# A change to a kernel

A Trainium2 kernel in raw Bass. Each change is traced through the code before it is run; then its result is given, and at the end why.

## The inputs

From the reference program:

~~~python
kernel_name = 'mk_conv_preact_d2_conv_nchw256_r2_c597e8'
~~~

The reference program's inputs, by name, type and shape:

~~~text
x: float32 [4, 128, 112, 112]
L0_conv_ln_gamma: float32 [128]
L0_conv_ln_beta: float32 [128]
L0_conv_w_qkv: float32 [384, 128]
L0_conv_b_qkv: float32 [384]
L0_conv_w_out: float32 [128, 128]
L0_conv_b_out: float32 [128]
L1_conv_Wqkv: float32 [128, 384]
L1_conv_bqkv: float32 [384]
L1_conv_dw_w: float32 [128, 1, 3, 3]
L1_conv_dw_b: float32 [128]
L1_conv_Wproj: float32 [128, 128]
L1_conv_bproj: float32 [128]
L1_conv_bn1_g: float32 [128]
L1_conv_bn1_b: float32 [128]
L1_conv_bn1_m: float32 [128]
L1_conv_bn1_v: float32 [128]
L1_conv_alpha1: float32 [1]
L1_conv_Wfc1: float32 [128, 1024]
L1_conv_bfc1: float32 [1024]
L1_conv_Wfc2: float32 [1024, 128]
L1_conv_bfc2: float32 [128]
L1_conv_bn2_g: float32 [128]
L1_conv_bn2_b: float32 [128]
L1_conv_bn2_m: float32 [128]
L1_conv_bn2_v: float32 [128]
L1_conv_alpha2: float32 [1]
~~~

## The kernel

This version passes the check below. Parts that the changes do not touch are left out, as marked.

~~~python
from contextlib import ExitStack
import numpy as np
import concourse.bass as bass
# ... lines 4 to 9 stand in the diff
P = 128
NIMG, C, H, W = 4, 128, 112, 112
HW = H * W
WIN, NH, HD = 8, 8, 16
STRIP_ROWS = WIN
STRIPS = H // STRIP_ROWS
STRIP = STRIP_ROWS * W
GROUP_PAIRS = (4, 3)
GROUP_FIRST = (0, 4)
GROUPS = 2 * STRIPS
QUADS = 4
VCOLS = 2 * (HD + 1)
BLOCK_ROWS = 4
BLOCK = BLOCK_ROWS * W
# ... lines 24 to 30 stand in the diff
GN_EPS, LN_EPS, BN_EPS = 1e-5, 1e-5, 1e-5
VEC = ["gamma", "beta", "bq", "bk", "bout", "dwb", "bproj", "g1", "b1", "m1", "v1", "a1", "bfc2",
       "g2", "b2", "m2", "v2", "a2", "mask_lo", "mask_hi", "bv", "blq"]
NVEC = len(VEC)
WMATS = ["wq", "wk", "wv", "wout", "lwq", "lwk", "lwv", "wproj"]
CMATS = ["ident", "gmat", "cmask", "bias_lk", "bias_lv"]
def build(nc, x_d, vec_d, fc1b_d, dw_d, wm_d, cm_d, w1_d, w2_d, sel_d, out_d):
    with ExitStack() as ctx:
        def sb(name, shape, dt=F32, stack=ctx):
            return stack.enter_context(nc.sbuf_tensor(name, shape, dt))
        def sem(name):
            return ctx.enter_context(nc.semaphore(name))
        ximg = sb("ximg", [P, HW])
        vec = sb("vec", [P, NVEC])
        fc1b = sb("fc1b", [P, NF])
# ... lines 46 to 55 stand in the diff
        par = sb("par", [P, 16])
        gstats = sb("gstats", [P, GROUPS, 6])
# ... lines 58 to 60 left out
        gcoef = sb("gcoef", [P, 4])
        ctxt = sb("ctxt", [P, P])
# ... lines 63 to 65 left out
        def v(name, n=1):
            k = VEC.index(name)
            return vec[:, k:k + n]
        def wmat(name):
            return wm[:, WMATS.index(name), :]
        def cmat(name):
            return cm[:, CMATS.index(name), :]
        PAR = ["bq_s", "bk_lo", "bk_hi", "s1", "B1", "cb", "s2", "B2", "r1", "r2"]
        def par_(name):
            k = PAR.index(name)
            return par[:, k:k + 1]
# ... lines 77 to 89 left out
        rden = sb("rden", [P, 2, 4, 8], F32, stack_b)
        oh = sb("oh", [P, 2, 512], F32, stack_b)
# ... lines 92 to 113 stand in the diff
        par_sq = sem("par_sq")
        par_chain = sem("par_chain")
        par_ready = sem("par_ready")
        cb_mm = sem("cb_mm")
        gst_ready = sem("gst_ready")
# ... lines 119 to 152 left out
        ot_ready = sem("ot_ready")
        out_mm = sem("out_mm")
# ... lines 155 to 176 stand in the diff
        y_ready = sem("y_ready")
        y_stored = [sem(f"y_stored{n}") for n in range(2)]
        NCONST = 8
        def windows(s, gg):
            w0, n = 2 * GROUP_FIRST[gg], 2 * GROUP_PAIRS[gg]
            a = ximg[:, bass.ds(s * STRIP, STRIP)]
# ... lines 183 to 186 left out
        def group_loop(eng, i, step, prologue, epilogue):
            prologue(i * GROUPS)
            def strip(s, g0):
                for gg in range(2):
                    def near(k, g=g0 + gg if g0 is not None else None):
                        return g is None or 0 <= g + k < GROUPS
                    step(i * GROUPS + s * 2 + gg, s, gg, near)
            strip(0, 0)
            with eng.Fori(1, STRIPS - 1) as s:
                strip(s, None)
# ... lines 197 to 238 stand in the diff
            for bb in range(2):
                sp.wait_ge(y_stored[bb], 16 * NIMG * STRIPS)
        @block.gpsimd
        def _(pool):
            g = nc.gpsimd
            g.memset(neghalf[:], -0.5).then_inc(ones_set, 1)
# ... lines 245 to 251 stand in the diff
            def gn_coef(n):
                pool.wait_ge(gvar_ready, n + 1)
                hold(pool)
                g.tensor_tensor(gcoef[:, 0:1], gdev[:, 1:2], neghalf[:, 0:1], ALU.pow).then_inc(grs_ready, 1)
                pool.wait_ge(grs_ready, n + 1)
                hold(pool)
# ... lines 258 to 270 left out
            def residual(G, s, gg):
# ... lines 272 to 274 left out
                g.tensor_tensor(xw, xw, by_window(ob[:, gg, :], gg), ALU.add).then_inc(x1_ready, 1)
            def step(G, s, gg, near):
                if near(-2):
                    residual(G - 2, s - 1, gg)
                if near(2):
                    ln_rstd(G + 2, gg)
            def epilogue(G0):
                for gg in range(2):
                    residual(G0 + GROUPS - 2 + gg, STRIPS - 1, gg)
# ... lines 284 to 300 stand in the diff
                act.wait_ge(xnt_mm, G + 1)
                a.activation(xn[:, gg, 0:n], bank[5][:, 0:n], ACT.Identity, bias=v("beta"),
                             scale=v("gamma")).then_inc(xn_ready, 1)
            def qk_evac(G, gg):
                n = P * GROUP_PAIRS[gg]
                act.wait_ge(q_mm, G + 1)
                for j in range(QUADS):
                    r = slice(32 * j, 32 * j + 32)
                    m = a.activation(qbd[r, gg, 0:n // 64, j, :],
                                     bank[4][r, 0:n].rearrange("p (w q) -> p w q", q=64), ACT.Identity,
                                     bias=par_("bq_s")[r], scale=float(HD) ** -0.5)
# ... lines 312 to 314 left out
                a.activation(kx[:, gg, 0:n // 64, 0, :], kp, ACT.Identity, bias=par_("bk_lo"),
                             scale=v("mask_lo"))
                a.activation(kx[:, gg, 0:n // 64, 1, :], kp, ACT.Identity, bias=par_("bk_hi"),
                             scale=v("mask_hi")).then_inc(k_ready, 1)
# ... lines 319 to 325 left out
            def ot_evac(G, gg):
                n = P * GROUP_PAIRS[gg]
                act.wait_ge(ot_mm, G + 1)
                a.activation(ot[:, gg, 0:n], bank[4][:, 0:n], ACT.Identity, bias=v("bv")).then_inc(ot_ready, 1)
# ... lines 330 to 338 left out
            def step(G, s, gg, near):
                if near(-2):
                    act.wait_ge(lnrs_ready, G + 1)
                    ob_evac(G - 2, gg)
                if near(1):
                    qk_evac(G + 1, 1 - gg)
                exps(G, gg)
                if near(2):
                    xn_evac(G + 2, gg)
                if near(-1):
                    ot_evac(G - 1, 1 - gg)
            def epilogue(G0):
                act.wait_ge(x1_ready, G0 + GROUPS - 2)
                ob_evac(G0 + GROUPS - 2, 0)
                ot_evac(G0 + GROUPS - 1, 1)
# ... lines 354 to 397 stand in the diff
            d.tensor_tensor(par_("bk_lo"), v("bk"), v("mask_lo"), ALU.mult)
# ... lines 399 to 405 stand in the diff
                    d.memset(vx[64 * s:64 * s + 64, b, :, :, c:c + 1], 1.0)
            dve.wait_ge(par_chain, 2)
            d.tensor_tensor(par_("r1"), par_("r1"), v("g1"), ALU.mult)
            d.tensor_tensor(par_("r2"), par_("r2"), v("g2"), ALU.mult).then_inc(par_chain, 1)
            dve.wait_ge(par_chain, 3)
            d.tensor_tensor(par_("B1"), v("m1"), par_("r1"), ALU.mult)
            d.tensor_tensor(par_("B2"), v("m2"), par_("r2"), ALU.mult)
            d.tensor_tensor(par_("s1"), par_("r1"), v("a1"), ALU.add)
            d.tensor_tensor(par_("s2"), par_("r2"), v("a2"), ALU.add).then_inc(par_chain, 1)
            dve.wait_ge(par_chain, 4)
            d.tensor_tensor(par_("B1"), v("b1"), par_("B1"), ALU.subtract)
# ... lines 417 to 422 stand in the diff
                hold(dve)
                d.bn_aggr(mv[:], gstats[:]).then_inc(gmv_ready, 1)
# ... lines 425 to 427 left out
                d.tensor_tensor(gdev[:, 0:1], mv[:, 0:1], gmv[:, 0:1], ALU.subtract).then_inc(gdev1, 1)
                dve.wait_ge(gdev1, n * 2 + 2)
                d.tensor_tensor(gdev[:, 0:1], gdev[:, 0:1], gdev[:, 0:1], ALU.mult).then_inc(gdev_ready, 1)
                dve.wait_ge(gvar_mm, n + 1)
                d.scalar_tensor_tensor(gdev[:, 1:2], bank[7][:, 2:3], GN_EPS, gmv[:, 1:2], ALU.add,
                                       ALU.add).then_inc(gvar_ready, 1)
            def gn_apply(G, s, gg):
                d.tensor_scalar(by_window(xg[:, gg, :], gg), windows(s, gg), gcoef[:, 0:1],
                                gcoef[:, 1:2], ALU.mult, ALU.add).then_inc(xg_ready, 1)
# ... lines 437 to 454 left out
            def v_evac(G, gg):
                n = GROUP_PAIRS[gg]
                dve.wait_ge(v_mm, G + 1)
                for w2 in range(2):
                    for s in range(2):
                        src = bank[4][64 * w2:64 * w2 + 64, 0:P * n]\
                            .rearrange("p (t j s d) -> p t j s d", j=QUADS, s=2, d=HD)[:, :, :, s, :]
                        dst = vx[64 * s:64 * s + 64, gg, w2:2 * n:2, :, (HD + 1) * s:(HD + 1) * s + HD]
# ... lines 463 to 479 left out
            def normalise(G, gg, h):
# ... lines 481 to 483 left out
                d.reciprocal(rden[:, gg, 2 * h:2 * h + k, :], src[:, :, :, HD]).then_inc(rden_ready, 1)
                dve.wait_ge(rden_ready, G * 2 + 1 + h)
                r = rden[:, gg, 2 * h:2 * h + k, :].unsqueeze(3).to_broadcast([P, k, 8, HD])
                dst = oh[:, gg, 2 * P * h:2 * P * h + P * k].rearrange("p (t e c) -> p t e c", e=8, c=HD)
                d.tensor_tensor(dst, src[:, :, :, 0:HD], r, ALU.mult).then_inc(oh_ready, 1)
# ... lines 489 to 497 left out
            def strip_stats(s, G):
                dve.wait_ge(x1_ready, G)
                for h in range(2):
                    src = ximg[:, bass.ds(s * STRIP + h * BLOCK, BLOCK)]
                    m = d.bn_stats(gstats[:, bass.ds(s * 2 + h, 1), :].rearrange("p a c -> p (a c)"), src)
                return m
            def step(G, s, gg, near):
                if near(2):
                    gn_apply(G + 2, s + 1, gg)
                maxima(G, gg)
                if near(-1):
                    normalise(G - 1, 1 - gg, 0)
                mt_evac(G, gg)
                if near(-1):
                    normalise(G - 1, 1 - gg, 1)
                if near(2):
                    ln_stats(G + 2, gg)
                if near(1):
                    cast_qk(G + 1, 1 - gg)
                if near(2):
                    ln_norm(G + 2, gg)
                if near(1):
                    v_evac(G + 1, 1 - gg)
                if gg == 1 and near(-2):
                    strip_stats(s - 1, G - 1)
            def epilogue(G0):
# ... lines 524 to 536 stand in the diff
                group_loop(dve, i, step, prologue, epilogue)
# ... lines 538 to 603 stand in the diff
                mm(bank[7][:, 0:2], cmat("gmat"), mv[:], start=True, stop=True).then_inc(gmean_mm, 1)
                pe.wait_ge(gdev_ready, n + 1)
                mm(bank[7][:, 2:3], cmat("gmat"), gdev[:, 0:1], start=True, stop=True).then_inc(gvar_mm, 1)
            def ln_transpose(G, gg):
                pe.wait_ge(xg_ready, G + 1)
                for t in range(GROUP_PAIRS[gg]):
                    m = tr(bank[5][:, P * t:P * t + P], xg[:, gg, P * t:P * t + P], cmat("ident"))
# ... lines 611 to 616 left out
            def project_q(G, gg):
                n = P * GROUP_PAIRS[gg]
                pe.wait_ge(xn_ready, G + 1)
                mm(bank[4][:, 0:n], wmat("wq"), xn[:, gg, 0:n], start=True, stop=True).then_inc(q_mm, 1)
            def project_k(G, gg):
                n = P * GROUP_PAIRS[gg]
                mm(bank[5][:, 0:n], wmat("wk"), xn[:, gg, 0:n], start=True, stop=True).then_inc(k_mm, 1)
# ... lines 624 to 663 left out
            def out_project(G, gg):
                n = P * GROUP_PAIRS[gg]
                pe.wait_ge(ot_ready, G + 1)
                mm(bank[5][:, 0:n], wmat("wout"), ot[:, gg, 0:n], start=True, stop=True).then_inc(out_mm, 1)
# ... lines 668 to 676 left out
            def step(G, s, gg, near):
                ng = 1 - gg
                if near(-1):
                    pe.wait_ge(prob_ready, G)
                score_rows(G, gg)
                if near(1):
                    pe.wait_ge(xn_ready, G + 2)
                if near(-2):
                    out_project(G - 2, gg)
                if near(1):
                    if not near(-2):
                        pe.wait_ge(v_ready, G + 1)
                    project_q(G + 1, ng)
                    if near(-2):
                        pe.wait_ge(ob_ready, G - 1)
                    project_k(G + 1, ng)
                if near(-1):
                    pe.wait_ge(prob_ready, G)
                    pe.wait_ge(v_ready, G)
                    if near(-2):
                        pe.wait_ge(oh_ready, G * 2 - 2)
                    attend(G - 1, ng, 0)
                if near(1):
                    pe.wait_ge(q_ready, G + 2)
                else:
                    pe.wait_ge(ot_ready, G - 1)
                transpose_maxima(G, gg)
                if near(-1):
                    attend(G - 1, ng, 1)
                if near(2):
                    pe.wait_ge(k_ready, G + 2)
                    ln_transpose(G + 2, gg)
                pe.wait_ge(mt_ready, G + 1)
                score_cols(G, gg, 0)
                if near(1):
                    project_v(G + 1, ng)
                score_cols(G, gg, 1)
                if near(2):
                    ln_back(G + 2, gg)
                if near(-1):
                    if near(1):
                        pe.wait_ge(v_ready, G + 2)
                    out_transpose(G - 1, ng)
# ... lines 720 to 728 left out
            with pe.Fori(0, NIMG) as i:
                group_norm(i * 2)
# ... lines 731 to 813 stand in the diff
    eye = np.eye(P, dtype=np.float32)
# ... lines 815 to 817 left out
    cmask = (head[:, None] == head[None, :]).astype(np.float32) * np.float32(HD ** -0.5)
# ... lines 819 to 823 left out
def kernel(**inputs):
# ... lines 825 to 827 left out
    eye, gmat, cmask, sel, mask_lo, mask_hi = _constants()
# ... lines 829 to 870 left out
~~~

## The check

Each version is built for the chip and then run in the instruction-level simulator with its race detector on. The run must end, and the outputs must be finite and agree with the reference within bounds. A version can fail by a data race, a semaphore race, a deadlock, NaN or inf, wrong values, a read of memory that it has not written, or a refusal by the build. The simulator fills memory that was never written with NaN and refuses most reads of bytes that still belong to an earlier tile. The race detector takes semaphore waits and drains, with what follows from them, as order. Queue order serves between TensorE's matmuls and transposes, except in the row-tile case below; on another engine it does not order a compute instruction's write after an earlier compute instruction's read, whatever the distance. It also counts as data races, when nothing orders them, two engines on one PSUM bank and 32-partition quadrant, reads included; two matmuls from different row tiles of one tiling mode into one bank and quadrant; and two Pool instructions in which different Q7 cores both read or both write the same 16 partitions, the cores being counted from each operand's start partition. A wait on an engine's compute instruction covers its earlier compute instructions. Most reads of SBUF or PSUM bytes last written under another tensor's name are refused, padding included.

## Change 1, to the kernel above

~~~diff
--- before.py
+++ after.py
@@ -4,6 +4,7 @@
 from concourse import mybir
 F32 = mybir.dt.float32
 BF16 = mybir.dt.bfloat16
+F32R = mybir.dt.float32r
 ALU = mybir.AluOpType
 ACT = mybir.ActivationFunctionType
 AX = mybir.AxisListType
@@ -24,7 +25,12 @@
 BLOCKS = H // BLOCK_ROWS
 CM = 1024
 NF = CM // P
+QUADS_D = BLOCKS // 4
+Q_AT = 3
+FC2_LAG = 4
+CTX_LAG = 2
 QW = W + 2
+RING = 4 * BLOCK_ROWS + 2
 KV_TILES = STRIP // P
 KV_CHUNKS = ((0, 2), (2, 2), (4, 2), (6, 1))
 TAPS = [(dy, dx) for dy in range(3) for dx in range(3)]
@@ -46,10 +52,12 @@
         dw = sb("dw", [P, 9])
         wm = sb("wm", [P, len(WMATS), P])
         cm = sb("cm", [P, len(CMATS), P])
-        w1 = sb("w1", [P, CM])
-        w2 = sb("w2", [P, NF, P])
+        w1s = [sb(f"w1_{n}", [P, CM], F32R) for n in ("hi", "lo")]
+        w2s = [sb(f"w2_{n}", [P, NF, P], F32R) for n in ("hi", "lo")]
+        lws = [sb(f"lw_{n}", [P, 3, P], F32R) for n in ("hi", "lo")]
+        mtaps = [sb(f"mtap_{n}", [P, 9, P], F32R) for n in ("hi", "lo")]
+        qring = [sb(f"qring_{n}", [P, RING, QW], F32R) for n in ("hi", "lo")]
         wp9 = sb("wp9", [P, 9, P])
-        mtap = sb("mtap", [P, 9, P])
         ident16 = sb("ident16", [P, P], BF16)
         sel16 = sb("sel16", [32, 16, P], BF16)
         neghalf = sb("neghalf", [P, 4])
@@ -92,22 +100,35 @@
         ot = sb("ot", [P, 2, 512], F32, stack_b)
         ob = sb("ob", [P, 2, 512], F32, stack_b)
         stack_b.close()
-        stack_c = ctx.enter_context(ExitStack())
-        qimg = sb("qimg", [P, (H + 2) * QW], F32, stack_c)
-        tst = sb("tst", [P, 2, STRIP], F32, stack_c)
-        kv = sb("kv", [P, 2, 2, 2, P], F32, stack_c)
-        krel = sb("krel", [P, 2, 2, P], F32, stack_c)
-        tb = sb("tb", [P, BLOCK], F32, stack_c)
-        zb = sb("zb", [P, BLOCK], F32, stack_c)
-        t1 = sb("t1", [P, 2, BLOCK], F32, stack_c)
-        hb = sb("hb", [P, NF, BLOCK], F32, stack_c)
-        sel_f = hb[0:32, :, :].rearrange("p a b -> p (a b)")[:, 0:16 * P]
-        z2 = sb("z2", [P, BLOCK], F32, stack_c)
-        z3 = sb("z3", [P, BLOCK], F32, stack_c)
-        yb = sb("yb", [P, 2, BLOCK], F32, stack_c)
+        stack_c = ExitStack()
+        tfull = sb("tfull", [P, 2, STRIP], F32, stack_c)
+        tsth = sb("tsth", [P, 2, STRIP], F32R, stack_c)
+        tstl = sb("tstl", [P, 2, STRIP], F32R, stack_c)
+        kv = sb("kv", [P, 4, 2, 2, P], F32, stack_c)
+        krel = sb("krel", [P, 4, 2, P], F32, stack_c)
+        stack_c.close()
+        stack_s = ExitStack()
+        w1f = sb("w1f", [P, CM], F32, stack_s)
+        w2f = sb("w2f", [P, NF, P], F32, stack_s)
+        sel_f = sb("sel_f", [32, 16 * P], F32, stack_s)
+        stack_s.close()
+        tf = sb("tf", [P, 4, BLOCK])
+        tbh = sb("tbh", [P, 2, BLOCK], F32R)
+        tbl = sb("tbl", [P, 2, BLOCK], F32R)
+        qf = sb("qf", [P, BLOCK])
+        zb = sb("zb", [P, BLOCK])
+        t1 = sb("t1", [P, 2, BLOCK])
+        t1h = sb("t1h", [P, BLOCK], F32R)
+        t1l = sb("t1l", [P, BLOCK], F32R)
+        hf = sb("hf", [P, 2, BLOCK])
+        hh = sb("hh", [P, NF, BLOCK], F32R)
+        hl = sb("hl", [P, NF, BLOCK], F32R)
+        z2 = sb("z2", [P, BLOCK])
+        z3 = sb("z3", [P, BLOCK])
+        yb = sb("yb", [P, 2, BLOCK])
         bank = [ctx.enter_context(nc.psum_tensor(f"bank{n}", [P, 512], F32)) for n in range(8)]
         consts_loaded = sem("consts_loaded")
-        x_loaded = sem("x_loaded")
+        x_loaded = [sem(f"x_loaded{n}") for n in range(2)]
         ones_set = sem("ones_set")
         waits_passed = sem("waits_passed")
         consts_cast = sem("consts_cast")
@@ -155,22 +176,34 @@
         ob_ready = sem("ob_ready")
         x1_ready = sem("x1_ready")
         pad_ready = sem("pad_ready")
-        tst_ready = sem("tst_ready")
+        tfull_ready = sem("tfull_ready")
+        tsth_ready = sem("tsth_ready")
+        tstl_ready = sem("tstl_ready")
+        tf_ready = sem("tf_ready")
+        tbh_ready = sem("tbh_ready")
+        tbl_ready = sem("tbl_ready")
         lq_mm = sem("lq_mm")
-        lq_ready = sem("lq_ready")
+        qh_ready = sem("qh_ready")
+        ql_ready = sem("ql_ready")
+        weights_hi = sem("weights_hi")
+        weights_lo = sem("weights_lo")
         kv_mm = sem("kv_mm")
         kv_ready = sem("kv_ready")
         krel_ready = sem("krel_ready")
         ctx_mm = sem("ctx_mm")
         ctxt_ready = sem("ctxt_ready")
         mtap_mm = sem("mtap_mm")
-        mtap_ready = sem("mtap_ready")
-        tb_ready = sem("tb_ready")
+        mtaph_ready = sem("mtaph_ready")
+        mtapl_ready = sem("mtapl_ready")
         conv_mm = sem("conv_mm")
         zb_ready = sem("zb_ready")
         t1_ready = sem("t1_ready")
+        t1h_ready = sem("t1h_ready")
+        t1s_ready = sem("t1s_ready")
         h_mm = sem("h_mm")
-        h_ready = sem("h_ready")
+        hf_ready = sem("hf_ready")
+        hh_ready = sem("hh_ready")
+        hl_ready = sem("hl_ready")
         ff_mm = sem("ff_mm")
         z2_ready = sem("z2_ready")
         t2_ready = sem("t2_ready")
@@ -197,42 +230,54 @@
             strip(STRIPS - 1, GROUPS - 2)
             epilogue(i * GROUPS)
         def block_loop(eng, i, step):
-            def strip(s):
-                for bb in range(2):
-                    step(i * BLOCKS + s * 2 + bb, s, s * 2 + bb, bb,
-                         isinstance(s, int) and s == STRIPS - 1 and bb == 1)
-            strip(0)
-            with eng.Fori(1, STRIPS - 1) as s:
-                strip(s)
-            strip(STRIPS - 1)
+            def four(h, b0):
+                for u in range(4):
+                    def near(k, b=b0 + u if b0 is not None else None):
+                        return b is None or 0 <= b + k < BLOCKS
+                    step(i * BLOCKS + h * 4 + u, h * 2 + u // 2, h * 4 + u, u, near)
+            four(0, 0)
+            with eng.Fori(1, QUADS_D - 1) as h:
+                four(h, None)
+            four(QUADS_D - 1, BLOCKS - 4)
+        def ring_rows(u):
+            return slice(1 + BLOCK_ROWS * u, 1 + BLOCK_ROWS * (u + 1))
+        def ring_copies(u, prev, after):
+            return ([(RING - 1, 0)] if u == 0 and prev else []) + \
+                   ([(0, BLOCK_ROWS - 1)] if u == 3 and after else [])
         def hold(eng):
             eng.sem_inc(waits_passed, 1)
         block = ctx.enter_context(nc.Block())
         @block.sync
         def _(sp):
             for dst, src in ((vec, vec_d), (fc1b, fc1b_d), (dw, dw_d), (wm, wm_d), (cm, cm_d),
-                             (w1, w1_d), (w2, w2_d), (sel_f, sel_d)):
-                sp.dma_start(dst[:] if dst is not sel_f else sel_f, src).then_inc(consts_loaded, 16)
+                             (w1f, w1_d), (w2f, w2_d), (sel_f, sel_d)):
+                sp.dma_start(dst[:], src).then_inc(consts_loaded, 16)
             for s in range(STRIPS):
+                if s >= 2:
+                    sp.wait_ge(x_loaded[s % 2], 16 * (s // 2))
                 sp.dma_start(ximg[:, s * STRIP:(s + 1) * STRIP],
-                             x_d[0, :, s * STRIP:(s + 1) * STRIP]).then_inc(x_loaded, 16)
+                             x_d[0, :, s * STRIP:(s + 1) * STRIP]).then_inc(x_loaded[s % 2], 16)
             def store(i, b, bb, B):
                 sp.wait_ge(y_ready, B + 1)
                 sp.dma_start(out_d[bass.ds(i, 1), :, bass.ds(b * BLOCK, BLOCK)].rearrange("a p n -> p (a n)"),
                              yb[:, bb, :]).then_inc(y_stored[bb], 16)
             with sp.Fori(0, NIMG - 1) as i:
-                def strip(s, last):
+                def strip(h, sp_, last):
+                    s = h * 2 + sp_
                     for bb in range(2):
                         store(i, s * 2 + bb, bb, i * BLOCKS + s * 2 + bb)
+                    sp.wait_ge(x_loaded[sp_], (i * (STRIPS // 2) + (STRIPS // 2) + h) * 16)
                     if last:
                         for bb in range(2):
                             sp.wait_ge(y_stored[bb], (i + 1) * (16 * STRIPS))
                     sp.dma_start(ximg[:, bass.ds(s * STRIP, STRIP)],
                                  x_d[bass.ds(i + 1, 1), :, bass.ds(s * STRIP, STRIP)]
-                                 .rearrange("a p n -> p (a n)")).then_inc(x_loaded, 16)
-                with sp.Fori(0, STRIPS - 1) as s:
-                    strip(s, False)
-                strip(STRIPS - 1, True)
+                                 .rearrange("a p n -> p (a n)")).then_inc(x_loaded[sp_], 16)
+                with sp.Fori(0, STRIPS // 2 - 1) as h:
+                    strip(h, 0, False)
+                    strip(h, 1, False)
+                strip(STRIPS // 2 - 1, 0, False)
+                strip(STRIPS // 2 - 1, 1, True)
             with sp.Fori(0, STRIPS) as s:
                 for bb in range(2):
                     store(NIMG - 1, s * 2 + bb, bb, (NIMG - 1) * BLOCKS + s * 2 + bb)
@@ -245,7 +290,9 @@
             g.memset(vx[:], 0.0).then_inc(ones_set, 1)
             g.memset(mx[:], 0.0).then_inc(ones_set, 1)
             g.memset(qbd[:], 0.0).then_inc(ones_set, 1)
-            pool.wait_ge(ones_set, 4)
+            for q in qring:
+                g.memset(q[:].bitcast(F32), 0.0).then_inc(ones_set, 1)
+            pool.wait_ge(ones_set, 6)
             pool.wait_ge(par_sq, 2)
             g.tensor_tensor(par_("r1"), par_("s1"), neghalf[:, 0:1], ALU.pow).then_inc(par_chain, 1)
             g.tensor_tensor(par_("r2"), par_("s2"), neghalf[:, 0:1], ALU.pow).then_inc(par_chain, 1)
@@ -284,17 +331,26 @@
             with pool.Fori(0, NIMG) as i:
                 gn_coef(i * 2)
                 group_loop(pool, i, step, prologue, epilogue)
-                pool.wait_ge(x1_ready, (i + 1) * GROUPS)
-                hold(pool)
-                qv = qimg[:].rearrange("p (r c) -> p r c", c=QW)
-                g.memset(qv[:, 0:1, :], 0.0)
-                g.memset(qv[:, H + 1:H + 2, :], 0.0)
-                g.memset(qv[:, 1:H + 1, 0:1], 0.0)
-                g.memset(qv[:, 1:H + 1, QW - 1:QW], 0.0).then_inc(pad_ready, 1)
                 gn_coef(i * 2 + 1)
+                with pool.Fori(0, STRIPS // 2) as h:
+                    for sp in range(2):
+                        pool.wait_ge(tsth_ready, i * STRIPS + h * 2 + sp + 1)
+                        g.tensor_tensor(tstl[:, sp, :], tfull[:, sp, :], tsth[:, sp, :].bitcast(F32),
+                                        ALU.subtract).then_inc(tstl_ready, 1)
+                for row, b in ((RING - 1, BLOCKS - 5), (0, BLOCKS - 4)):
+                    pool.wait_ge(conv_mm, i * BLOCKS + b + 1)
+                    hold(pool)
+                    for q in qring:
+                        m = g.memset(q[:, row, :].bitcast(F32), 0.0)
+                    m.then_inc(pad_ready, 1)
         @block.scalar
         def _(act):
             a = nc.scalar
+            act.wait_ge(consts_loaded, 16 * NCONST)
+            a.activation(w1s[0][:], w1f[:], ACT.Copy)
+            a.activation(w2s[0][:], w2f[:], ACT.Copy)
+            a.activation(lws[0][:], wm[:, WMATS.index("lwq"):WMATS.index("lwq") + 3, :], ACT.Copy)\
+                .then_inc(weights_hi, 1)
             act.wait_ge(par_ready, 1)
             def xn_evac(G, gg):
                 n = P * GROUP_PAIRS[gg]
@@ -354,44 +410,77 @@
                 ob_evac(G0 + GROUPS - 1, 1)
             with act.Fori(0, NIMG) as i:
                 group_loop(act, i, step, prologue, epilogue)
-                act.wait_ge(pad_ready, i + 1)
-                def krel_evac(K, cc, n):
-                    act.wait_ge(kv_ready, K + 1)
-                    a.activation(krel[:, cc % 2, 0:n, :], kv[:, cc % 2, 0:n, 0, :], ACT.Relu)\
-                        .then_inc(krel_ready, 1)
-                def strip_c(s, first):
-                    for bb in range(2):
-                        B = i * BLOCKS + s * 2 + bb
-                        act.wait_ge(lq_mm, B + 1)
-                        rows = qimg[:, bass.ds((s * 2 + bb) * (BLOCK_ROWS * QW) + QW, BLOCK_ROWS * QW)]
-                        a.activation(rows.rearrange("p (r c) -> p r c", c=QW)[:, :, 1:W + 1],
-                                     bank[4 + bb][:, 0:BLOCK].rearrange("p (r c) -> p r c", c=W),
-                                     ACT.Relu, bias=v("blq")).then_inc(lq_ready, 1)
+                def high_strip(s, sp):
+                    act.wait_ge(tfull_ready, i * STRIPS + s + 1)
+                    a.activation(tsth[:, sp, :], tfull[:, sp, :], ACT.Copy).then_inc(tsth_ready, 1)
+                def strip_c(s):
                     for cc, (_, n) in enumerate(KV_CHUNKS):
                         K = (i * STRIPS + s) * len(KV_CHUNKS) + cc
-                        if not (first and cc < 2):
-                            act.wait_ge(ctx_mm, K - 1)
-                        krel_evac(K, cc, n)
-                strip_c(0, True)
-                with act.Fori(1, STRIPS) as s:
-                    strip_c(s, False)
+                        act.wait_ge(kv_ready, K + 1)
+                        a.activation(krel[:, cc, 0:n, :], kv[:, cc, 0:n, 0, :], ACT.Relu)\
+                            .then_inc(krel_ready, 1)
+                high_strip(0, 0)
+                with act.Fori(0, STRIPS // 2 - 1) as h:
+                    high_strip(h * 2 + 1, 1)
+                    strip_c(h * 2)
+                    high_strip(h * 2 + 2, 0)
+                    strip_c(h * 2 + 1)
+                high_strip(STRIPS - 1, 1)
+                strip_c(STRIPS - 2)
+                strip_c(STRIPS - 1)
+                def tb_high(B, u):
+                    act.wait_ge(tf_ready, B + 1)
+                    a.activation(tbh[:, u % 2, :], tf[:, u, :], ACT.Copy).then_inc(tbh_ready, 1)
+                def q_high(B, u, prev=True, after=True):
+                    act.wait_ge(lq_mm, B + 1)
+                    if prev:
+                        act.wait_ge(ql_ready, B)
+                    a.activation(qf[:], bank[5][:, 0:BLOCK], ACT.Relu, bias=v("blq"))
+                    rows = bank[5][:, 0:BLOCK].rearrange("p (r c) -> p r c", c=W)
+                    for ring, row in ring_copies(u, prev, after):
+                        a.activation(qring[0][:, ring, 1:W + 1], rows[:, row, :], ACT.Relu, bias=v("blq"))
+                    a.activation(qring[0][:, ring_rows(u), 1:W + 1], rows, ACT.Relu, bias=v("blq"))\
+                        .then_inc(qh_ready, 1)
+                def hidden(B, j):
+                    H = B * NF + j
+                    act.wait_ge(h_mm, H + 1)
+                    if j >= 2:
+                        act.wait_ge(hl_ready, H - 1)
+                    a.activation(hf[:, j % 2, :], bank[j % 4][:, 0:BLOCK], ACT.Gelu,
+                                 bias=fc1b[:, j:j + 1]).then_inc(hf_ready, 1)
+                    act.wait_ge(hf_ready, H + 1)
+                    a.activation(hh[:, j, :], hf[:, j % 2, :], ACT.Copy).then_inc(hh_ready, 1)
+                def t1_high(B):
+                    act.wait_ge(zb_ready, B + 1)
+                    a.activation(t1h[:], zb[:], ACT.Identity, bias=par_("B1"), scale=par_("s1"))\
+                        .then_inc(t1h_ready, 1)
+                def step_d(B, s, b, u, near):
+                    if near(2):
+                        tb_high(B + 2, (u + 2) % 4)
+                    for j in range(NF):
+                        hidden(B, j)
+                        if j == Q_AT and near(2):
+                            q_high(B + 2, (u + 2) % 4, after=near(3))
+                    if near(1):
+                        t1_high(B + 1)
+                B0 = i * BLOCKS
+                tb_high(B0, 0)
+                tb_high(B0 + 1, 1)
+                q_high(B0, 0, prev=False)
                 act.wait_ge(mtap_mm, i + 1)
                 for t in range(3):
-                    m = a.activation(mtap[:, 3 * t:3 * t + 3, :],
+                    m = a.activation(mtaps[0][:, 3 * t:3 * t + 3, :],
                                      bank[t][:, 0:3 * P].rearrange("p (t o) -> p t o", o=P), ACT.Copy)
-                m.then_inc(mtap_ready, 1)
-                def step_d(B, s, b, bb, last):
-                    for j in range(NF):
-                        act.wait_ge(h_mm, B * NF + j + 1)
-                        a.activation(hb[:, j, :], bank[j % 4][:, 0:BLOCK], ACT.Gelu,
-                                     bias=fc1b[:, j:j + 1]).then_inc(h_ready, 1)
+                m.then_inc(mtaph_ready, 1)
+                q_high(B0 + 1, 1)
+                t1_high(B0)
                 block_loop(act, i, step_d)
         @block.vector
         def _(dve):
             d = nc.vector
             dve.wait_ge(consts_loaded, 16 * NCONST)
             d.tensor_copy(ident16[:], cmat("ident"))
-            d.tensor_copy(sel16[:].rearrange("p a b -> p (a b)"), sel_f).then_inc(consts_cast, 1)
+            d.tensor_copy(sel16[:].rearrange("p a b -> p (a b)"), sel_f[:]).then_inc(consts_cast, 1)
             for t in range(9):
                 d.tensor_scalar(wp9[:, t, :], wmat("wproj"), dw[:, t:t + 1], None, ALU.mult)
             d.tensor_scalar(par_("bq_s"), v("bq"), float(HD) ** -0.5, None, ALU.mult)
@@ -399,7 +488,7 @@
             d.tensor_tensor(par_("bk_hi"), v("bk"), v("mask_hi"), ALU.mult)
             d.tensor_scalar(par_("s1"), v("v1"), BN_EPS, None, ALU.add).then_inc(par_sq, 1)
             d.tensor_scalar(par_("s2"), v("v2"), BN_EPS, None, ALU.add).then_inc(par_sq, 1)
-            dve.wait_ge(ones_set, 4)
+            dve.wait_ge(ones_set, 6)
             for s in range(2):
                 c = (HD + 1) * s + HD
                 for b in range(2):
@@ -417,6 +506,11 @@
             d.tensor_tensor(par_("B2"), v("b2"), par_("B2"), ALU.subtract)
             dve.wait_ge(cb_mm, 1)
             d.tensor_tensor(par_("cb"), bank[7][:, 0:1], v("bproj"), ALU.add).then_inc(par_ready, 1)
+            dve.wait_ge(weights_hi, 1)
+            d.tensor_tensor(w1s[1][:], w1f[:], w1s[0][:].bitcast(F32), ALU.subtract)
+            d.tensor_tensor(w2s[1][:], w2f[:], w2s[0][:].bitcast(F32), ALU.subtract)
+            d.tensor_tensor(lws[1][:], wm[:, WMATS.index("lwq"):WMATS.index("lwq") + 3, :],
+                            lws[0][:].bitcast(F32), ALU.subtract).then_inc(weights_lo, 1)
             dve.wait_ge(par_ready, 1)
             def group_norm(n):
                 dve.wait_ge(gst_ready, n + 1)
@@ -524,13 +618,16 @@
                 normalise(G0 + GROUPS - 1, 1, 0)
                 normalise(G0 + GROUPS - 1, 1, 1)
                 strip_stats(STRIPS - 1, G0 + GROUPS).then_inc(gst_ready, 1)
-            with dve.Fori(0, NIMG) as i:
-                dve.wait_ge(x_loaded, (i + 1) * (16 * STRIPS))
-                hold(dve)
-                with dve.Fori(0, GROUPS) as h:
-                    d.bn_stats(gstats[:, bass.ds(h, 1), :].rearrange("p a c -> p (a c)"),
-                               ximg[:, bass.ds(h * BLOCK, BLOCK)])
-                d.engine_nop().then_inc(gst_ready, 1)
+            def loaded_stats(s):
+                for h in range(2):
+                    src = ximg[:, bass.ds(s * STRIP + h * BLOCK, BLOCK)]
+                    m = d.bn_stats(gstats[:, bass.ds(s * 2 + h, 1), :].rearrange("p a c -> p (a c)"), src)
+                return m
+            for s in range(STRIPS):
+                dve.wait_ge(x_loaded[s % 2], 16 * (s // 2 + 1))
+                m = loaded_stats(s)
+            m.then_inc(gst_ready, 1)
+            def image(i, next_image):
                 group_norm(i * 2)
                 dve.wait_ge(gcoef_ready, i * 2 + 1)
                 hold(dve)
@@ -538,66 +635,120 @@
                 group_norm(i * 2 + 1)
                 dve.wait_ge(gcoef_ready, i * 2 + 2)
                 hold(dve)
-                def norm_strip(s, sp):
-                    d.tensor_scalar(tst[:, sp, :], ximg[:, bass.ds(s * STRIP, STRIP)], gcoef[:, 0:1],
-                                    gcoef[:, 1:2], ALU.mult, ALU.add).then_inc(tst_ready, 1)
-                def strip_c(s, first):
+                def norm_strip(s, sp, reuse=True):
+                    if reuse:
+                        dve.wait_ge(tstl_ready, i * STRIPS + s - 1)
+                    d.tensor_scalar(tfull[:, sp, :], ximg[:, bass.ds(s * STRIP, STRIP)], gcoef[:, 0:1],
+                                    gcoef[:, 1:2], ALU.mult, ALU.add).then_inc(tfull_ready, 1)
+                def strip_c(s):
                     for cc, (_, n) in enumerate(KV_CHUNKS):
-                        K = (i * STRIPS + s) * len(KV_CHUNKS) + cc
-                        dve.wait_ge(kv_mm, K + 1)
-                        if not (first and cc < 2):
-                            dve.wait_ge(ctx_mm, K - 1)
-                        src = bank[2 + cc % 2][:, 0:2 * P * n].rearrange("p (t c) -> p t c", c=2 * P)
+                        dve.wait_ge(kv_mm, (i * STRIPS + s) * len(KV_CHUNKS) + cc + 1)
+                        src = bank[2 + cc][:, 0:2 * P * n].rearrange("p (t c) -> p t c", c=2 * P)
                         bias = cm[:, CMATS.index("bias_lk"):CMATS.index("bias_lk") + 2, :]\
                             .rearrange("p (a b) c -> p a (b c)", a=1).to_broadcast([P, n, 2 * P])
-                        d.tensor_tensor(kv[:, cc % 2, 0:n].rearrange("p t b c -> p t (b c)"), src, bias,
+                        d.tensor_tensor(kv[:, cc, 0:n].rearrange("p t b c -> p t (b c)"), src, bias,
                                         ALU.add).then_inc(kv_ready, 1)
-                norm_strip(0, 0)
-                norm_strip(1, 1)
-                strip_c(0, True)
-                norm_strip(2, 0)
-                strip_c(1, False)
-                with dve.Fori(1, STRIPS // 2 - 1) as h:
+                norm_strip(0, 0, False)
+                norm_strip(1, 1, False)
+                with dve.Fori(0, STRIPS // 2 - 1) as h:
                     for sp in range(2):
-                        norm_strip(h * 2 + sp + 1, 1 - sp)
-                        strip_c(h * 2 + sp, False)
-                norm_strip(STRIPS - 1, 1)
-                strip_c(STRIPS - 2, False)
-                strip_c(STRIPS - 1, False)
-                dve.wait_ge(ctx_mm, (i + 1) * (STRIPS * len(KV_CHUNKS)))
-                d.tensor_tensor(ctxt[:], bank[6][:, 0:P], cmat("cmask"), ALU.mult).then_inc(ctxt_ready, 1)
-                def mix(B, b, bb):
-                    d.tensor_scalar(tb[:], ximg[:, bass.ds(b * BLOCK, BLOCK)], gcoef[:, 0:1],
-                                    gcoef[:, 1:2], ALU.mult, ALU.add).then_inc(tb_ready, 1)
-                    dve.wait_ge(tb_ready, B + 1)
+                        strip_c(h * 2 + sp)
+                        norm_strip(h * 2 + sp + 2, sp)
+                strip_c(STRIPS - 2)
+                strip_c(STRIPS - 1)
+                def norm_block(B, b, u):
+                    d.tensor_scalar(tf[:, u, :], ximg[:, bass.ds(b * BLOCK, BLOCK)], gcoef[:, 0:1],
+                                    gcoef[:, 1:2], ALU.mult, ALU.add).then_inc(tf_ready, 1)
+                def tb_low(B, u):
+                    dve.wait_ge(tbh_ready, B + 1)
+                    d.tensor_tensor(tbl[:, u % 2, :], tf[:, u, :], tbh[:, u % 2, :].bitcast(F32),
+                                    ALU.subtract).then_inc(tbl_ready, 1)
+                def q_low(B, u, prev=True, after=True):
+                    dve.wait_ge(qh_ready, B + 1)
+                    rows = qf[:].rearrange("p (r c) -> p r c", c=W)
+                    for ring, row in ring_copies(u, prev, after):
+                        d.tensor_tensor(qring[1][:, ring, 1:W + 1], rows[:, row, :],
+                                        qring[0][:, ring, 1:W + 1].bitcast(F32), ALU.subtract)
+                    d.tensor_tensor(qring[1][:, ring_rows(u), 1:W + 1], rows,
+                                    qring[0][:, ring_rows(u), 1:W + 1].bitcast(F32), ALU.subtract)\
+                        .then_inc(ql_ready, 1)
+                def h_low(B, j):
+                    dve.wait_ge(hh_ready, B * NF + j + 1)
+                    d.tensor_tensor(hl[:, j, :], hf[:, j % 2, :], hh[:, j, :].bitcast(F32),
+                                    ALU.subtract).then_inc(hl_ready, 1)
+                def mix(B, u):
                     dve.wait_ge(conv_mm, B + 1)
-                    d.scalar_tensor_tensor(zb[:], bank[4 + bb][:, 0:BLOCK], par_("cb"), tb[:], ALU.add,
+                    d.scalar_tensor_tensor(zb[:], bank[4][:, 0:BLOCK], par_("cb"), tf[:, u, :], ALU.add,
                                            ALU.add).then_inc(zb_ready, 1)
                     dve.wait_ge(zb_ready, B + 1)
-                    d.tensor_scalar(t1[:, bb, :], zb[:], par_("s1"), par_("B1"), ALU.mult, ALU.add)\
+                    d.tensor_scalar(t1[:, u % 2, :], zb[:], par_("s1"), par_("B1"), ALU.mult, ALU.add)\
                         .then_inc(t1_ready, 1)
-                def step_d(B, s, b, bb, last):
-                    if not last:
-                        mix(B + 1, b + 1, 1 - bb)
+                    dve.wait_ge(t1_ready, B + 1)
+                    dve.wait_ge(t1h_ready, B + 1)
+                    d.tensor_tensor(t1l[:], t1[:, u % 2, :], t1h[:].bitcast(F32), ALU.subtract)\
+                        .then_inc(t1s_ready, 1)
+                def finish(B, s, b, bb, near):
                     dve.wait_ge(ff_mm, B + 1)
                     d.scalar_tensor_tensor(z2[:], bank[6 + bb][:, 0:BLOCK], v("bfc2"), t1[:, bb, :],
                                            ALU.add, ALU.add).then_inc(z2_ready, 1)
                     dve.wait_ge(z2_ready, B + 1)
                     d.tensor_scalar(z3[:], z2[:], par_("s2"), par_("B2"), ALU.mult, ALU.add)\
                         .then_inc(t2_ready, 1)
-                    if not (isinstance(b, int) and b < 2):
+                    if near(-2):
                         dve.wait_ge(y_stored[bb], (i * STRIPS + s) * 16)
                     dve.wait_ge(t2_ready, B + 1)
                     d.tensor_tensor(yb[:, bb, :], z3[:], ximg[:, bass.ds(b * BLOCK, BLOCK)],
                                     ALU.add).then_inc(y_ready, 1)
-                mix(i * BLOCKS, 0, 0)
+                def next_stats(s, sp):
+                    dve.wait_ge(x_loaded[sp], (i + 1) * (16 * STRIPS // 2) + s * 8 + (16 - 8 * sp))
+                    hold(dve)
+                    return loaded_stats(s)
+                def step_d(B, s, b, u, near):
+                    if near(2):
+                        tb_low(B + 2, (u + 2) % 4)
+                    for j in range(NF):
+                        h_low(B, j)
+                        if j == Q_AT + 1 and near(2):
+                            q_low(B + 2, (u + 2) % 4, after=near(3))
+                    if near(3):
+                        norm_block(B + 3, b + 3, (u + 3) % 4)
+                    if next_image and u % 2 == 1 and near(-4):
+                        next_stats(s - 2, u // 2)
+                    if near(1):
+                        mix(B + 1, (u + 1) % 4)
+                    finish(B, s, b, u % 2, near)
+                B0 = i * BLOCKS
+                dve.wait_ge(tstl_ready, (i + 1) * STRIPS)
+                for b in range(2):
+                    norm_block(B0 + b, b, b)
+                tb_low(B0, 0)
+                dve.wait_ge(ctx_mm, (i + 1) * (STRIPS * len(KV_CHUNKS)))
+                d.tensor_tensor(ctxt[:], bank[6][:, 0:P], cmat("cmask"), ALU.mult).then_inc(ctxt_ready, 1)
+                tb_low(B0 + 1, 1)
+                norm_block(B0 + 2, 2, 2)
+                q_low(B0, 0, prev=False)
+                dve.wait_ge(mtaph_ready, i + 1)
+                for t in range(3):
+                    m = d.tensor_tensor(mtaps[1][:, 3 * t:3 * t + 3, :],
+                                        bank[t][:, 0:3 * P].rearrange("p (t o) -> p t o", o=P),
+                                        mtaps[0][:, 3 * t:3 * t + 3, :].bitcast(F32), ALU.subtract)
+                m.then_inc(mtapl_ready, 1)
+                q_low(B0 + 1, 1)
+                mix(B0, 0)
                 block_loop(dve, i, step_d)
+                if next_image:
+                    next_stats(STRIPS - 2, 0)
+                    next_stats(STRIPS - 1, 1).then_inc(gst_ready, 1)
+            with dve.Fori(0, NIMG - 1) as i:
+                image(i, True)
+            image(NIMG - 1, False)
         @block.tensor
         def _(pe):
             mm = nc.tensor.matmul
             tr = nc.tensor.transpose
             pe.wait_ge(consts_loaded, 16 * NCONST)
             pe.wait_ge(consts_cast, 1)
+            pe.wait_ge(weights_lo, 1)
             mm(bank[7][:, 0:1], wmat("wproj"), v("dwb"), start=True, stop=True).then_inc(cb_mm, 1)
             def group_norm(n):
                 pe.wait_ge(gmv_ready, n + 1)
@@ -731,83 +882,99 @@
                 group_loop(pe, i, step, prologue, epilogue)
                 group_norm(i * 2 + 1)
                 pe.wait_ge(ob_ready, (i + 1) * GROUPS)
-                def lq(s, sp, bb):
-                    B = i * BLOCKS + s * 2 + bb
-                    mm(bank[4 + bb][:, 0:BLOCK], wmat("lwq"), tst[:, sp, bb * BLOCK:(bb + 1) * BLOCK],
-                       start=True, stop=True).then_inc(lq_mm, 1)
-                def lkv(sp, cc):
+                def lkv(s, sp, cc):
                     t0, n = KV_CHUNKS[cc]
                     for t in range(n):
-                        m = mm(bank[2 + cc % 2][:, 2 * P * t:2 * P * t + 2 * P],
-                               tst[:, sp, P * (t0 + t):P * (t0 + t) + P],
-                               wm[:, WMATS.index("lwk"):WMATS.index("lwk") + 2, :].rearrange("p a b -> p (a b)"),
-                               start=True, stop=True)
+                        c = slice(P * (t0 + t), P * (t0 + t) + P)
+                        for k, (x, w) in enumerate(((tsth, lws[0]), (tsth, lws[1]), (tstl, lws[0]))):
+                            if cc == 0 and t == 0 and k == 2:
+                                pe.wait_ge(tstl_ready, i * STRIPS + s + 1)
+                            m = mm(bank[2 + cc][:, 2 * P * t:2 * P * t + 2 * P], x[:, sp, c],
+                                   w[:, 1:3, :].rearrange("p a b -> p (a b)"), start=(k == 0), stop=(k == 2))
                     m.then_inc(kv_mm, 1)
                 def context(K, cc, first=False, last=False):
                     n = KV_CHUNKS[cc][1]
                     pe.wait_ge(krel_ready, K + 1)
                     for t in range(n):
-                        m = mm(bank[6][:, 0:P], kv[:, cc % 2, t, 1, :], krel[:, cc % 2, t, :],
+                        m = mm(bank[6][:, 0:P], kv[:, cc, t, 1, :], krel[:, cc, t, :],
                                start=(first and t == 0), stop=(last and t == n - 1), skip_group_check=True)
                     m.then_inc(ctx_mm, 1)
+                NK = len(KV_CHUNKS)
                 def strip_c(s, sp, first):
-                    K0 = (i * STRIPS + s) * len(KV_CHUNKS)
-                    pe.wait_ge(tst_ready, i * STRIPS + s + 1)
-                    for bb in range(2):
-                        if not first:
-                            pe.wait_ge(lq_ready, i * BLOCKS + s * 2 + bb - 1)
-                        lq(s, sp, bb)
-                    for cc in range(len(KV_CHUNKS)):
-                        if cc >= 2:
-                            pe.wait_ge(kv_ready, K0 + cc - 1)
-                        elif not first:
-                            pe.wait_ge(kv_ready, K0 + cc - 1)
-                        lkv(sp, cc)
-                        if cc > 0:
-                            context(K0 + cc - 1, cc - 1, first=(first and cc == 1))
-                        elif not first:
-                            context(K0 - 1, len(KV_CHUNKS) - 1)
+                    pe.wait_ge(tsth_ready, i * STRIPS + s + 1)
+                    for cc in range(NK):
+                        lkv(s, sp, cc)
+                        if cc >= CTX_LAG or not first:
+                            context((i * STRIPS + s) * NK + cc - CTX_LAG, (cc - CTX_LAG) % NK,
+                                    first=(first and cc == CTX_LAG))
                 strip_c(0, 0, True)
                 strip_c(1, 1, False)
                 with pe.Fori(1, STRIPS // 2) as h:
                     for sp in range(2):
                         strip_c(h * 2 + sp, sp, False)
-                context((i + 1) * (STRIPS * len(KV_CHUNKS)) - 1, len(KV_CHUNKS) - 1, last=True)
+                for cc in range(NK - CTX_LAG, NK):
+                    context((i + 1) * (STRIPS * NK) - NK + cc, cc, last=(cc == NK - 1))
+                def split_mm(out, w, x, start=True, stop=True):
+                    mm(out, w[0], x[0], start=start, stop=False)
+                    mm(out, w[1], x[0], start=False, stop=False)
+                    return mm(out, w[0], x[1], start=False, stop=stop)
+                def lq(B, u):
+                    pe.wait_ge(tbh_ready, B + 1)
+                    pe.wait_ge(tbl_ready, B + 1)
+                    split_mm(bank[5][:, 0:BLOCK], [w[:, 0, :] for w in lws],
+                             [tbh[:, u % 2, :], tbl[:, u % 2, :]]).then_inc(lq_mm, 1)
+                def conv(B, u, near):
+                    pe.wait_ge(ql_ready, B + 2 if near(1) else B + 1)
+                    if not near(1):
+                        pe.wait_ge(pad_ready, (i + 1) * 2)
+                    for t, (dy, dx) in enumerate(TAPS):
+                        src = [q[:, BLOCK_ROWS * u + dy:BLOCK_ROWS * (u + 1) + dy, dx:dx + W] for q in qring]
+                        m = split_mm(bank[4][:, 0:BLOCK], [mt[:, t, :] for mt in mtaps], src,
+                                     start=(t == 0), stop=(t == 8))
+                    m.then_inc(conv_mm, 1)
+                def fc1(B, j):
+                    if j >= 4:
+                        pe.wait_ge(hf_ready, B * NF + j - 3)
+                    out = bank[j % 4][:, 0:BLOCK]
+                    w = [x[:, P * j:P * j + P] for x in w1s]
+                    if j == 0:
+                        pe.wait_ge(t1h_ready, B + 1)
+                    mm(out, w[0], t1h[:], start=True, stop=False)
+                    mm(out, w[1], t1h[:], start=False, stop=False)
+                    if j == 0:
+                        pe.wait_ge(t1s_ready, B + 1)
+                    mm(out, w[0], t1l[:], start=False, stop=True).then_inc(h_mm, 1)
+                def fc2(B, u, j):
+                    out = bank[6 + u % 2][:, 0:BLOCK]
+                    pe.wait_ge(hh_ready, B * NF + j + 1)
+                    mm(out, w2s[0][:, j, :], hh[:, j, :], start=(j == 0), stop=False)
+                    mm(out, w2s[1][:, j, :], hh[:, j, :], start=False, stop=False)
+                    pe.wait_ge(hl_ready, B * NF + j + 1)
+                    m = mm(out, w2s[0][:, j, :], hl[:, j, :], start=False, stop=(j == NF - 1))
+                    if j == NF - 1:
+                        m.then_inc(ff_mm, 1)
+                def step_d(B, s, b, u, near):
+                    for j in range(NF):
+                        fc1(B, j)
+                        if j >= FC2_LAG:
+                            fc2(B, u, j - FC2_LAG)
+                        if j == Q_AT and near(2):
+                            lq(B + 2, (u + 2) % 4)
+                    if near(1):
+                        conv(B + 1, (u + 1) % 4, lambda k: near(k + 1))
+                    for j in range(NF - FC2_LAG, NF):
+                        fc2(B, u, j)
+                B0 = i * BLOCKS
+                lq(B0, 0)
                 pe.wait_ge(ctxt_ready, i + 1)
                 for t in range(3):
                     m = mm(bank[t][:, 0:3 * P], ctxt[:], wp9[:, 3 * t:3 * t + 3, :].rearrange("p a b -> p (a b)"),
                            start=True, stop=True)
                 m.then_inc(mtap_mm, 1)
-                pe.wait_ge(lq_ready, (i + 1) * BLOCKS)
-                pe.wait_ge(mtap_ready, i + 1)
-                def conv(B, b, bb):
-                    for t, (dy, dx) in enumerate(TAPS):
-                        src = qimg[:, bass.ds(b * (BLOCK_ROWS * QW) + dy * QW, BLOCK_ROWS * QW)]\
-                            .rearrange("p (r c) -> p r c", c=QW)[:, :, dx:dx + W]
-                        m = mm(bank[4 + bb][:, 0:BLOCK], mtap[:, t, :], src, start=(t == 0), stop=(t == 8))
-                    m.then_inc(conv_mm, 1)
-                def fc1(B, bb, j):
-                    pe.wait_ge(h_ready, B * NF + j - 3) if j >= 4 else None
-                    mm(bank[j % 4][:, 0:BLOCK], w1[:, P * j:P * j + P], t1[:, bb, :], start=True,
-                       stop=True).then_inc(h_mm, 1)
-                def fc2(B, bb, j):
-                    pe.wait_ge(h_ready, B * NF + j + 1)
-                    m = mm(bank[6 + bb][:, 0:BLOCK], w2[:, j, :], hb[:, j, :], start=(j == 0),
-                           stop=(j == NF - 1))
-                    if j == NF - 1:
-                        m.then_inc(ff_mm, 1)
-                LAG = 3
-                def step_d(B, s, b, bb, last):
-                    pe.wait_ge(t1_ready, B + 1)
-                    for j in range(NF):
-                        fc1(B, bb, j)
-                        if j >= LAG:
-                            fc2(B, bb, j - LAG)
-                    if not last:
-                        conv(B + 1, b + 1, 1 - bb)
-                    for j in range(NF - LAG, NF):
-                        fc2(B, bb, j)
-                conv(i * BLOCKS, 0, 0)
+                pe.wait_ge(qh_ready, B0 + 1)
+                lq(B0 + 1, 1)
+                pe.wait_ge(mtapl_ready, i + 1)
+                conv(B0, 0, lambda k: True)
                 block_loop(pe, i, step_d)
 _HEAD_ORDER = np.concatenate([np.arange(HD) + HD * (j + 4 * s) for j in range(QUADS) for s in range(2)])
 def _constants():
~~~

### Trace

1. The hunks, in order.
   - Header: adds `F32R`, the constants `QUADS_D` = 7, `Q_AT`, `FC2_LAG`, `CTX_LAG`, and `RING` = 18.
   - Tensors: `w1`, `w2`, `mtap` become hi/lo F32R pairs; `lws` and `qring` are added; `qimg` goes. `stack_c` and `stack_s` are opened and closed, then phase D buffers are allocated.
   - Semaphores: `x_loaded` becomes two; `weights_hi`, `weights_lo` and the split semaphores are added.
   - `block_loop` runs by fours; sync loads through two semaphores.
   - Pool: clears `qring` (`ones_set` reaches 6), makes `tstl`, clears ring rows 17 and 0.
   - Scalar: makes the hi weights at the start, then hi parts in phases C and D.
   - Vector: makes lo weights after `par_ready`, then lo parts, `mix`, `finish`, `next_stats`.
   - Tensor: waits on `weights_lo` at the start; split matmuls in phases C and D.

2. Space. Permanent growth: w pairs 16384 + `lws` 3072 + `mtaps` 9216 + `qring` 2·18·114·4 = 16416, less 12800 for the old `w1`, `w2`, `mtap`: 32288 bytes. The old closing set was about 94 KB with `qimg` 51984; the new one is about 64 KB. The part left out prevents a total.

3. Start-up loads. Eight sources feed `consts_loaded` and the waits are for `16 * NCONST` = 128, the full sum. `w1f`, `w2f`, `sel_f` share addresses with `stack_b` buffers. Could phase B overwrite them early? The Vector engine reads `sel_f` and the w tensors before `group_norm(0)`, and the scalar reads come before `weights_hi`, which Vector waits on. The first phase B write follows those reads, so the aliasing closes.

4. `x_loaded` counts. First trip: strips 0 and 1 go to separate semaphores; strip 2 waits for 16. For image 1, h = 0, the sync engine waits for (0·7 + 7 + 0)·16 = 112 before it issues the next load on that semaphore, so only one load per semaphore is in flight. `next_stats(s', sp)` with s' = 2h + sp wants 112(i+1) + 16h + 16, the count after exactly that load. The Trainium skill page on DMA asks for one semaphore per in-flight slot; this keeps to it.

5. Start-up order across engines, by hand.
   - Scalar: `act.wait_ge(consts_loaded, 16 * NCONST)`, three copies, `.then_inc(weights_hi, 1)`, then `act.wait_ge(par_ready, 1)`. It gives `weights_hi` = 1 with no help from Pool, Vector or Tensor.
   - Pool: six `ones_set` increments, then `pool.wait_ge(par_sq, 2)`, satisfied by the Vector engine, then `par_chain` reaches 2.
   - Vector: `consts_cast` = 1, `par_sq` = 2, `dve.wait_ge(ones_set, 6)`, the `par_chain` waits 2, 3, 4, then `dve.wait_ge(cb_mm, 1)`. Only below it comes `d.tensor_tensor(par_("cb"), bank[7][:, 0:1], ...)` with `par_ready`, then `dve.wait_ge(weights_hi, 1)` and the three subtractions that end in `.then_inc(weights_lo, 1)`.
   - Tensor: `pe.wait_ge(consts_loaded, 16 * NCONST)`, `pe.wait_ge(consts_cast, 1)`, the added `pe.wait_ge(weights_lo, 1)`, then `mm(bank[7][:, 0:1], wmat("wproj"), v("dwb"), ...).then_inc(cb_mm, 1)`.

6. Question: which of `cb_mm` and `weights_lo` can rise first? `cb_mm` is raised by a matmul that stands behind the tensor engine's wait for `weights_lo` ≥ 1. `weights_lo` is raised by a Vector instruction behind `dve.wait_ge(cb_mm, 1)`. The printed code has one increment of each, both at the places quoted. Each starts at 0. The architecture page of the Trainium skill says each engine has its own instruction stream and they meet only through semaphores; a wait on a stream holds what comes behind it. The Vector stream cannot step past its `cb_mm` wait to make the lo weights, and the tensor stream cannot step past its `weights_lo` wait. The cycle closes with both at 0, before any image work. The scalar engine stays at `par_ready`, and Pool at `gn_coef(0)`, which needs `gvar_ready`.

7. Remaining places, briefly: phase C banks. `lkv` writes bank 2+cc for strip s+1; `context` for (s, cc) waited on `krel_ready`, which follows `kv_ready`, and is issued two chunks later, before the rewrite. For cc = 0, context 0 ran at chunk 2 of strip s. `kv` and `krel` slots close the same way.

8. The ring. Conv of slot u reads rows 4u to 4u+5, so u = 3 needs row 17 and u = 0 needs row 0. `ring_copies` fills row 17 from slot 0 and row 0 from slot 3. Pool clears row 17 after conv of block 23 and row 0 after block 24; conv of 27 waits `pad_ready` ≥ 2(i+1). `q_high(B+2)` overwrites the slot of B−2 after `lq_mm`, which lies behind conv of B on the tensor queue. Closes.

9. Phase D slots. `hf` for j < 2 has no explicit wait, but `h_mm` of the next block lies behind `t1s_ready`, which Vector raises after `h_low` for j = 7. `t1h`, `t1l`, and bank 4 are covered by `conv_mm` and `t1s_ready`. Bank 5 is reused after `ql_ready`. These close.

10. Operands: the bitcast reads keep each tensor's own name, and the lo parts are subtractions in SBUF or with one PSUM input. Nothing printed gives a refusal, though the Trainium skill does not say how the builder treats a zeroing through a bitcast of a float32r tensor.

11. Weighing. The cycle of step 6 depends on no timing and stands at the head of the run, ahead of any value or race in the later phases. The forecast is a hang: the tensor engine waiting for `weights_lo` and the Vector engine for `cb_mm`.

Verdict before the run: it deadlocks (chance of passing: 2 in 100).

### Result

The version deadlocked.

~~~text
DeadlockException: Deadlock detected!
simulate(): machine quiescent with 13 timeline(s) still parked — deadlock:
  Core 0: DVE waits for PE, PE waits for DVE.
  The program has branches, so an instruction said to be still to come may never run.
  Core 0: DVE is stuck at I-1622 (TensorTensor, kernel.py:508): cb_mm (Sem109) is 0 and must be >= 1. PE I-4094 (Matmult, kernel.py:752) would add 1, but PE is stuck at it.
  Core 0: PE is stuck at I-4094 (Matmult, kernel.py:752): weights_lo (Sem160) is 0 and must be >= 1. DVE I-1626 (TensorTensor, kernel.py:512) would add 1, but comes 3 instructions after I-1622, where DVE is stuck.
  Core 0: SP is stuck at I-6476 (FusedRegOps, just before kernel.py:262): y_ready (Sem181) is 0 and must be >= 1. DVE I-2288 (TensorTensor, kernel.py:700) would add 1, but comes 341 instructions after I-1622, where DVE is stuck; 23 more instructions would add to it.
  Core 0: ACT is stuck at I-464 (RegisterMove, just before kernel.py:358): par_ready (Sem108) is 0 and must be >= 1. DVE I-1622 (TensorTe
~~~

## Trying a fix

Step 6 found this: DVE is stuck on cb_mm (Sem109) at 0, PE on weights_lo (Sem160) at 0, each behind the other. SP waits downstream; the ACT line is cut. The matmul of wproj and dwb needs no split weights, so the added wait belongs below it.

~~~diff
--- before.py
+++ after.py
@@ -749,6 +749,6 @@
             pe.wait_ge(consts_loaded, 16 * NCONST)
             pe.wait_ge(consts_cast, 1)
+            mm(bank[7][:, 0:1], wmat("wproj"), v("dwb"), start=True, stop=True).then_inc(cb_mm, 1)
             pe.wait_ge(weights_lo, 1)
-            mm(bank[7][:, 0:1], wmat("wproj"), v("dwb"), start=True, stop=True).then_inc(cb_mm, 1)
             def group_norm(n):
                 pe.wait_ge(gmv_ready, n + 1)
~~~

cb_mm now rises after consts_loaded and consts_cast alone, so DVE reaches par_ready and, with weights_hi from ACT, raises weights_lo. PE still passes that wait before any split matmul. No count or space changes. The risk is a second fault hidden by the early hang: the ring rows, the buffers sharing addresses between phases, or the bitcast reads have not run yet. The printed waits appear to cover them. Chance of passing: 85 in 100.

The patched version passed the check.

The run confirms that the moved wait breaks the cycle and that no second fault shows in the simulator; the patched version was not run on a chip. The patch cures the fault and keeps the whole change: only one small matmul goes ahead of the wait, and the split matmuls still follow it. Placing Vector's weight subtractions above `dve.wait_ge(cb_mm, 1)` would break the cycle too, but no run tested that.

## Why change 1 failed

The rule is that a wait may not stand in front of the instruction on which its own producer depends. It follows from the code and the message, and from the Trainium skill's architecture page: engines have their own instruction streams and synchronize only through semaphores. Before the change, the bias matmul needed only `consts_loaded` and `consts_cast`, neither of which depends on it. A chip would hang too (not run).

The trace in hindsight. The trace's forecast was right, by the real cause. Steps 5 and 6 decided it.

Step 3 passes over the start-up writes when it says "The first phase B write follows those reads". Pool's memsets of `vx`, `mx` and `qbd` and Vector's memset of ones into `vx` come before the lo-weight subtractions. Whether these tensors overlap `w1f`, `w2f` or `sel_f` depends on left-out allocation lines; the pass of the patched version makes it likely that they do not.

Step 9 says "Bank 5 is reused after `ql_ready`". In each image the first reuse between blocks, `lq(B0 + 1, 1)`, waits on `qh_ready`; later ones follow the `ql_ready` wait in `conv`. The bank is still protected.

The deadlock itself settled none of steps 7 to 9. The patched version ran those phases and passed, so no fault was found there, which does not prove each argument in those steps.

To carry over. When a change adds a semaphore wait to one engine's stream, follow the producer of that semaphore back through every earlier wait on its own engine, and through the producers of those waits in turn, and check that none needs an instruction now placed behind the new wait.
